# A change to a kernel

A Trainium2 kernel in raw Bass. Each change is traced through the code before it is run; then its result is given, and at the end why.

## The inputs

The reference program's inputs, by name, type and shape:

~~~text
L0_attn_x: float32 [16, 256, 128]
L0_attn_Wq: float32 [128, 128]
L0_attn_Wk: float32 [128, 128]
L0_attn_Wv: float32 [128, 128]
L0_ffn_ln1_w: float32 [128]
L0_ffn_ln1_b: float32 [128]
L0_ffn_ln2_w: float32 [128]
L0_ffn_ln2_b: float32 [128]
L0_ffn_w_qkv: float32 [128, 384]
L0_ffn_b_qkv: float32 [384]
L0_ffn_w_o: float32 [128, 128]
L0_ffn_b_o: float32 [128]
L0_ffn_w_gate: float32 [128, 8]
L0_ffn_w1: float32 [8, 128, 512]
L0_ffn_b1: float32 [8, 512]
L0_ffn_w2: float32 [8, 512, 128]
L0_ffn_b2: float32 [8, 128]
L1_attn_P_q: float32 [16, 128, 64]
L1_attn_P_k: float32 [16, 128, 64]
L1_attn_P_v: float32 [16, 128, 64]
L1_attn_P_o: float32 [16, 128, 64]
L1_ffn_gate_w: float32 [16, 128]
L1_ffn_w1: float32 [16, 128, 256]
L1_ffn_w2: float32 [16, 256, 128]
~~~

## The kernel

This version passes the check below. Parts that the changes do not touch are left out, as marked.

~~~python
from contextlib import ExitStack
import concourse.bass as bass
from concourse import mybir
F32 = mybir.dt.float32
F32R = mybir.dt.float32r
BF16 = mybir.dt.bfloat16
I32 = mybir.dt.int32
U32 = mybir.dt.uint32
ALU = mybir.AluOpType
ACT = mybir.ActivationFunctionType
AX = mybir.AxisListType
ds = bass.ds
P = 128
# ... lines 14 to 29 left out
def build(nc, A, out):
    B, S, D = A["L0_attn_x"].shape
    NT = B * S // P
    QT = S // P
    HEADS = 16
    HD = D // HEADS
    GROUPS = 4
    UNITS = 8
    SCALE = 1.0 / float(HD) ** 0.5
    JOBS = 2 * B
# ... lines 40 to 52 left out
    with ExitStack() as ctx:
        def sb(name, shape, dt=F32, into=ctx):
            return into.enter_context(nc.sbuf_tensor(name, shape, dt))
        s = {n: ctx.enter_context(nc.semaphore(n)) for n in SEMAPHORES}
        rows_sent = [ctx.enter_context(nc.semaphore(f"rows_sent{j}")) for j in range(4)]
        m_sent = [ctx.enter_context(nc.semaphore(f"m_sent{j}")) for j in range(4)]
# ... lines 59 to 69 left out
        stats = sb("stats", [P, NT, 6])
        st = sb("st", [P, 6, NT])
        ident = sb("ident", [P, P])
        identb = sb("identb", [P, P], BF16)
        ones = sb("ones", [P, P])
        before = sb("before", [P, P])
        tri0 = sb("tri0", [P, 4, P], BF16)
        tri1 = sb("tri1", [P, 2, 2 * P], BF16)
        wo = sb("wo", [P, D])
        lnw = sb("lnw", [P, 4])
        bqk = sb("bqk", [P, 2])
        bv = sb("bv", [P, D])
# ... lines 82 to 88 left out
        xs = [sb(f"xs{a}", [P, QT, D]) for a in range(2)]
        xT = [sb(f"xT{a}", [P, S]) for a in range(2)]
# ... lines 91 to 134 left out
        with ExitStack() as first:
            nat = [sb(f"nat{a}", [P, 4, S], F32R, first) for a in range(2)]
            rows = [sb(f"rows{j}", [P, GROUPS, 2, S], F32R, first) for j in range(4)]
            va = [sb(f"va{j}", [P, QT, HEADS, 32], F32, first) for j in range(4)]
            negm = [sb(f"negm{a}", [P, QT, HEADS], F32, first) for a in range(2)]
            mT = [sb(f"mT{a}", [HEADS, S], F32R, first) for a in range(2)]
            probs = sb("probs", [P, 2, 4, S], F32, first)
            ctxT = sb("ctxT", [P, 4, S], F32, first)
            rec = sb("rec", [P, 2 * HEADS], F32, first)
            o = sb("o", [P, QT, D], F32, first)
            oT = sb("oT", [P, S], F32, first)
        for p in range(2):
            ex[p]["g"] = sb(f"eg{p}", [P, 4, HALF])
        U = [sb(f"U{p}", [P, 4, S]) for p in range(2)]
        EX0 = [sb(f"EX0{p}", [P, 4, P]) for p in range(2)]
        EX1 = [sb(f"EX1{p}", [P, 4, S]) for p in range(2)]
        DG = [sb(f"DG{p}", [P, 2, 4, P]) for p in range(2)]
        nm = [sb(f"nm{p}", [P, 2, 4]) for p in range(2)]
        den = [sb(f"den{p}", [P, QT, HEADS]) for p in range(2)]
        num = [sb(f"num{p}", [P, QT, HEADS]) for p in range(2)]
        share = [sb(f"share{p}", [P, QT, HEADS]) for p in range(2)]
        O1 = sb("O1", [P, HEADS * DV])
        O1T = sb("O1T", [P, HEADS // 2, P])
        ps = ctx.enter_context(nc.psum_tensor("ps", [P, 8, 512], F32))
        ps_s, ps_t, ps_pv, ps_m = ps[:, 0:2, :], ps[:, 2:4, :], ps[:, 4:6, :], ps[:, 6:8, :]
        LAYER = [dict(E=E0, src=YN), dict(E=E1, src=XN)]
        def flat(ap):
            return ap.rearrange("p a d -> p (a d)")
        block = ctx.enter_context(nc.Block())
        @block.sync
        def _(sp):
# ... lines 166 to 169 left out
            loads = [(wraw[:, i, :], A[n]) for i, n in enumerate(("L0_attn_Wq", "L0_attn_Wk", "L0_attn_Wv"))]
            loads += [(wqkv[1][:, :, :], A["L0_ffn_w_qkv"].rearrange("d (t e) -> d t e", t=3)), (wo[:, :], A["L0_ffn_w_o"])]
            loads += [(lnw[:, i:i + 1], A[n].rearrange("(d a) -> d a", a=1))
                      for i, n in enumerate(("L0_ffn_ln1_w", "L0_ffn_ln1_b", "L0_ffn_ln2_w", "L0_ffn_ln2_b"))]
            loads += [(bqk[:, t:t + 1], A["L0_ffn_b_qkv"][t * D:(t + 1) * D].rearrange("(e a) -> e a", a=1)) for t in range(2)]
            loads += [(bv[:, :], A["L0_ffn_b_qkv"][2 * D:3 * D].rearrange("(a e) -> a e", a=1).broadcast_to([P, D])),
# ... lines 176 to 178 left out
            for dst, src in loads:
                sp.dma_start(dst, src).then_inc(s["w_loaded"], 16)
            assert len(loads) == W_LOADS
            for dst, n in ((praw, "L1_attn_P_q"), (kraw, "L1_attn_P_k"), (oraw, "L1_attn_P_o")):
                sp.dma_start(dst[:, :, :], A[n].rearrange("h d k -> d h k")).then_inc(s["p_loaded"], 16)
            sp.dma_start(Pv[:, :].rearrange("d (h v) -> d h v", h=HEADS), A["L1_attn_P_v"].rearrange("h d v -> d h v")).then_inc(s["p_loaded"], 16)
            sp.wait_ge(s["zero_ready"], 1)
            for table, n in ((xg[0], ROWS0), (xg[1], ROWS1)):
                v = table[0:n, :].rearrange("(p r) c -> p (r c)", p=P)
# ... lines 188 to 204 stand in the diff
            def attention(pas):
                q0 = JOBS // 8 * pas
                stage(pas, q0, 0)
                stage(pas, q0, 1)
                if pas == 0:
                    sp.wait_ge(s["rows_init"], 12)
                send_rows(q0, 0)
                stage(pas, q0, 2)
                send_rows(q0, 1)
# ... lines 214 to 229 stand in the diff
                        if not (isinstance(i, int) and l == 0):
                            sp.wait_ge(s["rt_turned"], NT // 4 * l + 2 * i)
                        sp.dma_start(xr[p][:, :, :], LAYER[l]["src"][:, ds(8 * i + 4 * p, 4), :]).then_inc(rt_staged[p], 16)
                pair(0)
                with sp.Fori(1, NT // 8) as i:
                    pair(i)
# ... lines 236 to 242 left out
            def load_x(i, p):
                sp.dma_start(ex[p]["x"][:, 0:2, :], xg[0][ds(i * SLOTS, SLOTS), :].rearrange("(k p) d -> p k d", p=P)).then_inc(x_in[p], 16)
            def load_up(e, p):
                sp.dma_start(ex[p]["w1"][:, :], A["L0_ffn_w1"][ds(e, 1), :, :].rearrange("a d f -> d (a f)")).then_inc(up_in[p], 16)
                sp.dma_start(ex[p]["b1"][:, :], b1T[:, ds(e * (F0 // P), F0 // P)]).then_inc(up_in[p], 16)
            def load_down(e, p):
                sp.dma_start(ex[p]["w2"][:, :, :], A["L0_ffn_w2"][ds(e, 1), :, :].rearrange("a (f p) d -> p (a f) d", p=P)).then_inc(down_in[p], 16)
                sp.dma_start(ex[p]["b2"][:, :], A["L0_ffn_b2"][ds(e, 1), :].broadcast_to([P, D])).then_inc(down_in[p], 16)
            def expert_of(i):
                return sp.value_load(emap[0:1, ds(i, 1)], min_val=0, max_val=E0 - 1)
            def store_step(i, p):
                sp.wait_ge(s["e_added"], i + 1)
                sp.dma_start(yg[0][ds(i * SLOTS, SLOTS), :].rearrange("(k p) d -> p k d", p=P), ex[p]["y"][:, 0:2, :]).then_inc(e_stored[p], 16)
# ... lines 256 to 260 left out
            with sp.Fori(0, STEPS0 // 2 - 1) as h:
# ... lines 262 to 274 left out
            def stage1(b, p):
                if not isinstance(b, int):
                    sp.wait_ge(s["u_ready"], 5 * b - 9)
                sp.dma_start(xs[p][:, :, :], XN[:, ds(2 * b, 2), :]).then_inc(xs_staged[p], 16)
            stage1(0, 0)
            stage1(1, 1)
            with sp.Fori(0, B // 2 - 1) as h:
# ... lines 282 to 284 left out
            def load_tokens(e, p):
                sp.dma_start(ex[p]["x"][:, :, :], xg[1][ds(e * CAP, CAP), :].rearrange("(k p) d -> p k d", p=P)).then_inc(x_in[p], 16)
            def load_w1(e, p):
                sp.dma_start(ex[p]["w1"][:, 0:F1], A["L1_ffn_w1"][ds(e, 1), :, :].rearrange("a d f -> d (a f)")).then_inc(up_in[p], 16)
            def load_w2(e, p):
                sp.dma_start(ex[p]["w2"][:, 0:F1 // P, :], A["L1_ffn_w2"][ds(e, 1), :, :].rearrange("a (f p) d -> p (a f) d", p=P)).then_inc(down_in[p], 16)
            def store_expert(e, p):
                sp.wait_ge(s["e_added"], STEPS0 + e + 1)
                sp.dma_start(yg[1][ds(e * CAP, CAP), :].rearrange("(k p) d -> p k d", p=P), ex[p]["y"][:, :, :]).then_inc(e_stored[p], 16)
# ... lines 294 to 314 left out
        def _(pool):
            pool.memset(ident[:, :], 0.0).then_inc(s["ident_zero"], 1)
# ... lines 317 to 334 left out
            for j in range(4):
                pool.memset(rows[j][:, :, 0, :].bitcast(F32), 0.0).then_inc(s["rows_init"], 1)
                pool.memset(rows[j][:, :, 1, :].bitcast(F32), 1.0).then_inc(s["rows_init"], 1)
                pool.memset(va[j][:, :, :, :], 0.0).then_inc(s["ident_zero"], 1)
                pool.wait_ge(s["ident_zero"], 5 + j)
                pool.memset(va[j][:, :, :, HD:HD + 1], 1.0).then_inc(s["rows_init"], 1)
# ... lines 341 to 363 left out
            def diagonal(n, p):
                pool.wait_ge(s["exp0_done"], n + 1)
                if not (isinstance(n, int) and n < 2):
                    pool.wait_ge(s["diag_summed"], n - 1)
                eye = ident[:, :].unsqueeze(1).broadcast_to([P, 4, P])
                pool.tensor_tensor(DG[p][:, 0], EX0[p][:, :, :], eye, ALU.mult).then_inc(s["diag_masked"], 1)
                pool.wait_ge(s["exp1_done"], n + 1)
                pool.tensor_tensor(DG[p][:, 1], EX1[p][:, :, P:2 * P], eye, ALU.mult).then_inc(s["diag_masked"], 1)
            diagonal(0, 0)
            diagonal(1, 1)
            with pool.Fori(1, 2 * B) as h:
# ... lines 375 to 380 left out
        def _(act):
            def root(r):
                act.wait_ge(s["spread_ready"], r + 1)
                act.activation(st[:, 4, :], st[:, 3, :], ACT.Sqrt).then_inc(s["root_ready"], 1)
            act.wait_ge(s["ident_ready"], 1)
            act.activation(identb[:, :], ident[:, :], ACT.Copy).then_inc(s["consts_made"], 1)
# ... lines 387 to 389 left out
            act.activation(PqT[:, :, :], ps_s.rearrange("p b (c d) -> p (b c) d", d=D), ACT.Copy).then_inc(s["pq_copied"], 1)
            act.wait_ge(s["pk_turned"], 1)
            act.activation(PkT[:, :, :], ps_t.rearrange("p b (c d) -> p (b c) d", d=D), ACT.Copy).then_inc(s["pk_copied"], 1)
            act.wait_ge(s["po_turned"], 1)
            act.activation(PoT[:, :, :], ps_m.rearrange("p b (c d) -> p (b c) d", d=D), ACT.Copy).then_inc(s["po_copied"], 1)
            act.wait_ge(s["a_made"], 1)
            act.activation(AH[:, :, :].rearrange("p (c a) d -> p a c d", a=2), ps[:, 0:4, :].rearrange("p (a b) (c d) -> p a (b c) d", a=2, d=D), ACT.Copy, scale=float(DK) ** 0.5).then_inc(s["a_copied"], 1)
            def exps(n, u, skip=False):
                act.wait_ge(s["st_ready"], 8 * n + u + 1)
                if not skip:
                    act.wait_ge(s["pv_done"], 8 * n + u - 1)
                act.activation(probs[:, u % 2, :, :], ps_t.rearrange("p b (g q) -> p (b g) q", g=2), ACT.Exp,
# ... lines 402 to 425 stand in the diff
            act.activation(tmp[:, 1, :], tmp[:, 0, :], ACT.Exp).then_inc(s["odds_ready"], 1)
            attention(1)
            def gelu0(i, p):
                act.wait_ge(s["e_hidden"], i + 1)
                if not isinstance(i, int) or i >= 2:
                    act.wait_ge(s["e_out"], i - 1)
# ... lines 432 to 437 left out
            with act.Fori(1, STEPS0 // 2) as h:
# ... lines 439 to 443 left out
            def copy_u(b, g):
                if not (isinstance(b, int) and b == 0 and g < 2):
                    act.wait_ge(s["s1_ready"], 4 * b + g - 1)
                act.wait_ge(s["u_ready"], 5 * b + g + 2)
                act.activation(U[g % 2][:, :, :], ps_s.rearrange("p b (c q) -> p (b c) q", c=2), ACT.Copy).then_inc(s["u_copied"], 1)
            def exps1(b, g, p):
                n, gp = 4 * b + g, g % 2
                if not (isinstance(b, int) and b == 0 and g < 2):
# ... lines 452 to 458 left out
                for i in range(4):
                    last = act.activation(EX1[gp][:, i, :], ps[:, 3 + i // 2, (i % 2) * S:(i % 2 + 1) * S], ACT.Exp, bias=nm[gp][:, 1, i:i + 1],
                                          accum_out=den[p][:, 1, 4 * g + i:4 * g + i + 1])
                last.then_inc(s["exp1_done"], 1)
            def sequence(b, p):
                if not (isinstance(b, int) and b < 2):
# ... lines 465 to 474 left out
            with act.Fori(1, B // 2) as h:
# ... lines 476 to 481 left out
            with act.Fori(0, E1 // 2) as h:
                for p in range(2):
                    gelu1(2 * h + p, p)
        @block.vector
        def _(dve):
            steps = [0]
            def then(ins):
                steps[0] += 1
# ... lines 490 to 497 stand in the diff
                dve.tensor_tensor(st[:, 1, :], me, mo, ALU.subtract).then_inc(s["dve_step"], 1)
                steps[0] += 2
                then(dve.tensor_tensor(st[:, 2, :], ve, vo, ALU.add))
                then(dve.tensor_scalar(st[:, 0, :], st[:, 0, :], 0.5, None, ALU.mult))
                then(dve.scalar_tensor_tensor(out=st[:, 1, :], in0=st[:, 1, :], scalar=0.25, in1=st[:, 1, :], op0=ALU.mult, op1=ALU.mult))
                then(dve.scalar_tensor_tensor(out=st[:, 2, :], in0=st[:, 2, :], scalar=1.0 / D, in1=st[:, 1, :], op0=ALU.mult, op1=ALU.add))
# ... lines 504 to 512 stand in the diff
            layer_norm(1, XN, YN, "yn_ready", NT)
            dve.wait_ge(s["w_loaded"], 16 * W_LOADS)
            then(dve.tensor_tensor(HB[:, :, :], XN[:, :, :], bo[:, :].unsqueeze(1).broadcast_to([P, NT, D]), ALU.add))
            dve.wait_ge(s["w_turned"], 1)
            dve.tensor_copy(wqkv[0][:, :, :], ps_pv[:, 0, 0:3 * D].rearrange("p (t e) -> p t e", t=3)).then_inc(s["w_turned_copied"], 1)
            dve.tensor_copy(wg[1][:, :], ps_pv[:, 1, 0:E1]).then_inc(s["w_turned_copied"], 1)
            dve.tensor_copy(b1T[:, :], ps_pv[:, 1, E1:E1 + E0 * F0 // P]).then_inc(s["w_turned_copied"], 1)
            dve.wait_ge(s["consts_made"], 9)
            for dst, src in ((rev[:, :], revi[:, :]), (stepf[:, :], stepi[:, :]), (dump[:, :, :], dumpi[:, :, :]), (capb[:, :], capi[:, :])):
                then(dve.tensor_copy(dst, src))
            dve.wait_ge(s["rows_init"], 12)
            def attention(pas):
                q0 = JOBS // 8 * pas
# ... lines 526 to 554 stand in the diff
                    dve.tensor_reduce(negm[p][:, sq, :].rearrange("p (g i) -> p i g", i=4)[:, 2 * ip:2 * ip + 2, 2 * c:2 * c + 2],
# ... lines 556 to 562 stand in the diff
                    dve.wait_ge(s["rec_done"], n + 1)
                    for k in range(QT):
                        wk = ps_m[:, k, :].rearrange("p (c i dg r) -> p c i dg r", c=2, i=4, dg=2)
                        rk = rec[:, 16 * k:16 * k + 16].rearrange("p (c i dg) -> p c i dg", c=2, i=4)
                        ok = o[:, k, :].rearrange("p (c dg i e) -> p c i dg e", i=4, c=2, dg=2)
                        for c in range(2):
                            dve.tensor_tensor(ok[:, c], wk[:, c, :, :, 0:HD], rk[:, c].unsqueeze(3).broadcast_to([P, 4, 2, HD]),
                                              ALU.mult).then_inc(s["o_ready"], 1)
                def add(n):
# ... lines 572 to 608 stand in the diff
            def all_tiles(ap):
                return ap.unsqueeze(1).broadcast_to([P, NT, ap.shape[-1]])
            def all_experts(ap, E):
                return ap.unsqueeze(2).broadcast_to([P, NT, E])
            def route(l):
                L, E = LAYER[l], LAYER[l]["E"]
                r0 = NT // 4 * l
                with dve.Fori(0, NT // 8) as i:
                    for p in range(2):
                        n = r0 + 2 * i + p
                        dve.wait_ge(s["rt_turned"], n + 1)
                        if l == 0:
                            dve.tensor_scalar(rT[p][:, :], ps[:, p, :], lnw[:, 2:3], lnw[:, 3:4], ALU.mult, ALU.add).then_inc(s["rt_copied"], 1)
# ... lines 622 to 624 left out
                        dve.tensor_copy(LG[:, ds(8 * i + 4 * p, 4), 0:E], ps[:, 2 + p, 0:4 * E].rearrange("p (k e) -> p k e", k=4)).then_inc(s["rt_kept"], 1)
# ... lines 626 to 628 left out
                if l == 1:
                    dve.tensor_copy(tmp[:, 0, :], LG[:, :, 0]).then_inc(s["odds_ready"], 1)
                    dve.wait_ge(s["odds_ready"], 4)
                    then(dve.tensor_scalar(tb, ta, 1.0, None, ALU.add))
                    then(dve.reciprocal(lg, tb))
                for k in range(TOP):
                    then(dve.tensor_reduce(top[:, k, :], lg, AX.X, ALU.max))
                    then(dve.tensor_tensor(ta, lg, all_experts(top[:, k, :], E), ALU.is_equal))
                    then(dve.tensor_tensor(ta, ta, revb, ALU.mult))
                    then(dve.tensor_reduce(tj[:, k, :], ta, AX.X, ALU.max))
                    then(dve.tensor_tensor(OH[:, k, :, 0:E], revb, all_experts(tj[:, k, :], E), ALU.is_equal))
                    if k == 0:
                        then(dve.tensor_scalar(ta, OH[:, 0, :, 0:E], -1.0, 1.0, ALU.mult, ALU.add))
                        then(dve.tensor_tensor(lg, lg, ta, ALU.mult))
                        then(dve.scalar_tensor_tensor(out=lg, in0=OH[:, 0, :, 0:E], scalar=-3e38, in1=lg, op0=ALU.mult, op1=ALU.add))
                if l == 0:
                    dve.tensor_tensor(tmp[:, 0, :], top[:, 1, :], top[:, 0, :], ALU.subtract).then_inc(s["odds_ready"], 1)
                dve.tensor_tensor(rk, OH[:, 0, :, 0:E], OH[:, 1, :, 0:E], ALU.add).then_inc(s["sums_ready"], 1)
# ... lines 647 to 652 left out
                while k < NT:
                    dve.tensor_copy(b[:, 0:k, :], a[:, 0:k, :]).then_inc(s["dve_step"], 1)
                    steps[0] += 1
                    then(dve.tensor_tensor(b[:, k:NT, :], a[:, k:NT, :], a[:, 0:NT - k, :], ALU.add))
                    a, b, k = b, a, 2 * k
                then(dve.tensor_tensor(b, a, total, ALU.subtract))
                then(dve.tensor_tensor(rk, within, b, ALU.add))
                if l == 0:
                    then(dve.tensor_scalar(cnt[:, 0, :], a[:, NT - 1, :], float(SLOTS - 1), None, ALU.add))
# ... lines 662 to 716 left out
            def combine(l):
                with dve.Fori(0, NT // 2) as h:
                    for n in range(4):
# ... lines 720 to 724 left out
                        dve.scalar_tensor_tensor(out=x, in0=got[n][:, :], scalar=tw[:, k, ds(2 * h + t, 1)], in1=x,
                                                 op0=ALU.mult, op1=ALU.add).then_inc(s["combined"], 1)
# ... lines 727 to 731 left out
            def turn0(i, p):
# ... lines 733 to 735 left out
                dve.tensor_scalar(ex[p]["xT"][:, 0:SLOTS], ps[:, 4 + p, 0:SLOTS], lnw[:, 2:3], lnw[:, 3:4], ALU.mult, ALU.add).then_inc(s["e_copied"], 1)
            def add0(i, p, h):
# ... lines 738 to 740 left out
                dve.tensor_tensor(ex[p]["y"][:, 0:2, :], ps[:, 6 + p, 0:SLOTS].rearrange("p (k d) -> p k d", k=2),
                                  ex[p]["b2"][:, :].unsqueeze(1).broadcast_to([P, 2, D]), ALU.add).then_inc(s["e_added"], 1)
# ... lines 743 to 756 left out
            def turn_l1(b, p):
                dve.wait_ge(s["u_ready"], 5 * b + 1)
                dve.tensor_copy(xT[p][:, :], ps_s[:, 0, 0:S]).then_inc(s["u_copied"], 1)
# ... lines 760 to 767 left out
            def diagonal(b, g, p):
                n, gp = 4 * b + g, g % 2
                dve.wait_ge(s["diag_masked"], 2 * n + 2)
                dve.tensor_reduce(num[p][:, :, 4 * g:4 * g + 4], DG[gp][:, :, :, :], AX.X, ALU.add).then_inc(s["diag_summed"], 1)
            def shares(b, p):
# ... lines 773 to 775 left out
                dve.wait_ge(s["rec_done"], JOBS + b + 1)
                dve.tensor_tensor(share[p][:, :, :], share[p][:, :, :], num[p][:, :, :], ALU.mult).then_inc(s["share_ready"], 1)
                dve.wait_ge(s["share_ready"], b + 1)
            def weigh(b, k, p):
                dve.wait_ge(s["v1_ready"], 2 * b + k + 1)
                dve.tensor_tensor(O1[:, :].rearrange("p (h v) -> p h v", h=HEADS), ps[:, 5:7, :].rearrange("p b (h v) -> p (b h) v", v=DV),
                                  share[p][:, k, :].unsqueeze(2).broadcast_to([P, HEADS, DV]), ALU.mult).then_inc(s["o1_ready"], 1)
            def copy_o(b, k):
                dve.wait_ge(s["o1_turned"], 2 * b + k + 1)
                dve.tensor_copy(O1T[:, :, :], ps[:, 5:7, :].rearrange("p b (c t) -> p (b c) t", t=P)).then_inc(s["o1_copied"], 1)
            def add_y(b, k):
                dve.wait_ge(s["y_ready"], 2 * b + k + 1)
                x = flat(X[:, ds(2 * b + k, 1), :])
                dve.tensor_tensor(x, ps[:, 7, 0:D], x, ALU.add).then_inc(s["y_added"], 1)
# ... lines 790 to 814 left out
            with dve.Fori(0, B // 2 - 1) as h:
# ... lines 816 to 820 left out
            for k in range(QT):
                weigh(B - 1, k, 1)
                copy_o(B - 1, k)
                add_y(B - 1, k)
            dve.wait_ge(s["y_added"], QT * B)
            def turn1(e, p):
                dve.wait_ge(s["e_turned"], STEPS0 + e + 1)
                dve.tensor_copy(ex[p]["xT"][:, :], ps[:, 0:2, :].rearrange("p b n -> p (b n)")[:, 0:CAP]).then_inc(s["e_copied"], 1)
# ... lines 829 to 833 left out
            with dve.Fori(0, E1 // 2 - 1) as h:
# ... lines 835 to 842 left out
        def _(pe):
            pe.wait_ge(s["ident_ready"], 1)
            pe.wait_ge(s["w_loaded"], 16 * W_LOADS)
            for t in range(3):
                pe.transpose(ps_pv[:, 0, t * D:(t + 1) * D], wraw[:, t, :], ident[:, :])
            pe.transpose(ps_pv[:, 1, 0:E1], wg1raw[:, :], ident[0:E1, 0:E1])
            nb = E0 * F0 // P
            pe.transpose(ps_pv[:, 1, E1:E1 + nb], b1raw[:, :], ident[0:nb, 0:nb]).then_inc(s["w_turned"], 1)
            pe.wait_ge(s["p_loaded"], 64)
            for raw, bank, ready in ((praw, 0, "pq_turned"), (kraw, 2, "pk_turned"), (oraw, 6, "po_turned")):
                for c in range(HEADS // 2):
                    last = pe.transpose(ps[:, bank + c // 4, (c % 4) * D:(c % 4 + 1) * D], raw[:, 2 * c:2 * c + 2, :].rearrange("p a k -> p (a k)"), ident[:, :])
                last.then_inc(s[ready], 1)
            pe.wait_ge(s["pq_copied"], 1)
            pe.wait_ge(s["pk_copied"], 1)
            for h in range(HEADS):
                r = slice(DK * (h % 2), DK * (h % 2) + DK)
                c = 8 * (h % 2) + h // 2
                last = pe.matmul(ps[:, c // 4, (c % 4) * D:(c % 4 + 1) * D], PkT[r, h // 2, :], PqT[r, h // 2, :], start=True, stop=True)
            last.then_inc(s["a_made"], 1)
            pe.wait_ge(s["w_turned_copied"], 3)
            pe.wait_ge(s["po_copied"], 1)
            pe.wait_ge(s["a_copied"], 1)
            def attention(pas):
# ... lines 867 to 875 stand in the diff
                    pe.wait_ge(s["xt_copied"], 4 * q + j + 1)
                    for t in range(2):
                        pe.matmul(ps_m[:, 1, t * S:(t + 1) * S], w[:, t, :], xT[j % 2][:, :], start=True, stop=True)
                    for k in range(QT):
                        last = pe.matmul(ps_m[:, 0, S + k * P:S + (k + 1) * P], xT[j % 2][:, k * P:(k + 1) * P], w[:, 2, :], start=True, stop=True)
                    last.then_inc(s["qkv_done"], 1)
                def scores(n, j, u):
                    c, ip, sq = u // 4, u // 2 % 2, u % 2
                    if not (isinstance(n, int) and n == 0 and u == 0):
                        pe.wait_ge(s["s_reduced"], 8 * n + u)
                    for dg in range(2):
                        for di in range(2):
                            r = slice(32 * (2 * ip + di), 32 * (2 * ip + di) + 31)
                            last = pe.matmul(ps_s[:, di, dg * S:(dg + 1) * S], rows[j][r, 2 * c + dg, 0, sq * P:(sq + 1) * P],
                                             rows[j][r, 2 * c + dg, 1, :], start=True, stop=True)
                    last.then_inc(s["s_ready"], 1)
# ... lines 892 to 898 stand in the diff
                    if not (isinstance(n, int) and n == 0 and u == 0):
                        pe.wait_ge(s["exp_done"], 8 * n + u)
                    for dg in range(2):
                        for di in range(2):
                            r = slice(32 * (2 * ip + di), 32 * (2 * ip + di) + 32)
                            last = pe.matmul(ps_t[:, di, dg * S:(dg + 1) * S], rows[j][r, 2 * c + dg, 1, kt * P:(kt + 1) * P],
                                             rows[j][r, 2 * c + dg, 0, :], start=True, stop=True)
                    last.then_inc(s["st_ready"], 1)
                def values(n, j, u):
                    c, ip, kt = u // 4, u // 2 % 2, u % 2
                    pe.wait_ge(s["exp_done"], 8 * n + u + 1)
                    for x in range(4):
                        di, dg = x // 2, x % 2
# ... lines 912 to 987 stand in the diff
                def pair(i):
                    for p in range(2):
                        n = r0 + 2 * i + p
                        pe.wait_ge(rt_staged[p], 16 * (NT // 8 * l + i) + 16)
                        if not (isinstance(i, int) and l == 0):
                            pe.wait_ge(s["rt_kept"], r0 + 2 * i)
                        for k in range(4):
                            last = pe.transpose(ps[:, p, k * P:(k + 1) * P], xr[p][:, k, :], ident[:, :])
# ... lines 996 to 1001 left out
                with pe.Fori(1, NT // 8) as i:
# ... lines 1003 to 1009 left out
            pe.wait_ge(s["h_added"], B)
# ... lines 1011 to 1015 left out
            def turn(i, p, h):
                pe.wait_ge(x_in[p], 16 * h + 16)
                if not isinstance(i, int) or i >= 2:
                    pe.wait_ge(s["e_copied"], i - 1)
                for k in range(2):
                    last = pe.transpose(ps[:, 4 + p, k * P:(k + 1) * P], ex[p]["x"][:, k, :], ident[:, :])
                last.then_inc(s["e_turned"], 1)
            def hidden(i, p, h):
                pe.wait_ge(up_in[p], 32 * h + 32)
                pe.wait_ge(s["e_copied"], i + 1)
                if not isinstance(i, int) or i >= 2:
                    pe.wait_ge(s["e_gelu"], i - 1)
                for f in range(F0 // P):
                    last = pe.matmul(ps[:, 2 * p + f // 2, (f % 2) * SLOTS:(f % 2 + 1) * SLOTS], ex[p]["w1"][:, f * P:(f + 1) * P],
                                     ex[p]["xT"][:, 0:SLOTS], start=True, stop=True)
                last.then_inc(s["e_hidden"], 1)
            def result(i, p, h):
                pe.wait_ge(down_in[p], 32 * h + 32)
                pe.wait_ge(s["e_gelu"], i + 1)
                if not isinstance(i, int) or i >= 2:
# ... lines 1036 to 1041 left out
            turn(0, 0, 0)
# ... lines 1043 to 1060 left out
            def turn_x1(b, p, h):
                if not (isinstance(b, int) and b == 0):
                    pe.wait_ge(s["u_copied"], 5 * b)
                pe.wait_ge(xs_staged[p], 16 * (JOBS // 4) + 16 * h + 16)
# ... lines 1065 to 1091 left out
            def turn_o(b, k):
                pe.wait_ge(s["o1_ready"], 2 * b + k + 1)
                for c in range(HEADS // 2):
                    last = pe.transpose(ps[:, 5 + c // 4, (c % 4) * P:(c % 4 + 1) * P], O1[:, c * P:(c + 1) * P], ident[:, :])
                last.then_inc(s["o1_turned"], 1)
# ... lines 1097 to 1192 left out
~~~

## The check

Each version is built for the chip and then run in the instruction-level simulator with its race detector on. The run must end, and the outputs must be finite and agree with the reference within bounds. A version can fail by a data race, a semaphore race, a deadlock, NaN or inf, wrong values, a read of memory that it has not written, or a refusal by the build. The simulator fills memory that was never written with NaN and refuses most reads of bytes that still belong to an earlier tile. The race detector takes semaphore waits and drains, with what follows from them, as order. Queue order serves between TensorE's matmuls and transposes, except in the row-tile case below; on another engine it does not order a compute instruction's write after an earlier compute instruction's read, whatever the distance. It also counts as data races, when nothing orders them, two engines on one PSUM bank and 32-partition quadrant, reads included; two matmuls from different row tiles of one tiling mode into one bank and quadrant; and two Pool instructions in which different Q7 cores both read or both write the same 16 partitions, the cores being counted from each operand's start partition. A wait on an engine's compute instruction covers its earlier compute instructions. Most reads of SBUF or PSUM bytes last written under another tensor's name are refused, padding included.

## Change 1, to the kernel above

~~~diff
--- before.py
+++ after.py
@@ -188,17 +188,20 @@
                 for c in range(0, n, 2048):
                     sp.dma_start(v[:, c:c + 2048], zeros[:, :]).then_inc(s["tables_zeroed"], 16)
             def stage(pas, q, j):
+                q, j = q + j // 4, j % 4
                 src = (YN, XN)[pas]
                 if not isinstance(q, int) or 4 * q + j >= 2:
                     sp.wait_ge(s["xt_turned"], 4 * q + j - 1)
                 sp.dma_start(xs[j % 2][:, :, :], src[:, ds(8 * q + 2 * j - 2 * B * pas, 2), :]).then_inc(xs_staged[j], 16)
             def send_rows(q, j):
+                q, j = q + j // 4, j % 4
                 sp.wait_ge(s["qk_split"], 16 * q + 4 * j + 4)
                 for g in range(GROUPS):
                     for role, part, side, m in ((0, 2, 0, 1), (0, 1, 1, 1), (1, 0, 0, 2), (2, 2, 0, 2)):
                         sp.dma_start(rows[j][role:P:4, g, side:side + m, :].bitcast(F32),
                                      nat[j % 2][32 * g:32 * g + 32, part:part + m, :].bitcast(F32)).then_inc(rows_sent[j], 16)
             def send_m(q, j):
+                q, j = q + j // 4, j % 4
                 sp.wait_ge(s["m_copied"], 4 * q + j + 1)
                 for g in range(GROUPS):
                     sp.dma_start(rows[j][31:P:32, g, 0, :].bitcast(F32), mT[j % 2][4 * g:4 * g + 4, :].bitcast(F32)).then_inc(m_sent[j], 16)
@@ -214,16 +217,19 @@
                 stage(pas, q0, 3)
                 send_rows(q0, 2)
                 send_m(q0, 0)
-                send_m(q0, 1)
+                def job(q, j, more):
+                    send_m(q, j + 1)
+                    if more >= 4:
+                        stage(pas, q, j + 4)
+                    if more >= 3:
+                        send_rows(q, j + 3)
                 last = q0 + JOBS // 8 - 1
-                with sp.Fori(q0, last) as q:
-                    for j in range(4):
-                        stage(pas, q + 1, j)
-                        send_rows(q + (j + 3) // 4, (j + 3) % 4)
-                        send_m(q + (j + 2) // 4, (j + 2) % 4)
-                send_rows(last, 3)
-                send_m(last, 2)
-                send_m(last, 3)
+                job(q0, 0, 4)
+                with sp.Fori(q0, last - 1) as q:
+                    for j in range(1, 5):
+                        job(q, j, 4)
+                for j, more in ((1, 4), (2, 4), (3, 4), (4, 3), (5, 2), (6, 1)):
+                    job(last - 1, j, more)
             def route(l):
                 def pair(i):
                     for p in range(2):
@@ -402,24 +408,27 @@
                                scale=SCALE).then_inc(s["exp_done"], 1)
             def attention(pas):
                 q0 = JOBS // 8 * pas
-                def quad(q, first=False):
-                    for j in range(4):
-                        n = 4 * q + j
-                        for u in range(UNITS):
-                            exps(n, u, first and j == 0 and u < 2)
-                        act.wait_ge(s["pv_done"], 8 * n + 8)
-                        if not (first and j == 0):
-                            act.wait_ge(s["ct_turned"], n)
-                        act.activation(ctxT[:, :, :], ps_pv.rearrange("p b (c q) -> p (b c) q", c=2), ACT.Copy).then_inc(s["ct_copied"], 1)
-                        if pas == 0:
-                            act.wait_ge(s["ot_turned"], n + 1)
-                            act.activation(oT[:, :], ps_s[:, 1, 0:S], ACT.Copy).then_inc(s["ot_copied"], 1)
-                start = q0
+                def copy_o(n):
+                    act.wait_ge(s["ot_turned"], n + 1)
+                    act.activation(oT[:, :], ps_m[:, 0, 0:S], ACT.Copy).then_inc(s["ot_copied"], 1)
+                def job(n, first=False, new=False):
+                    for u in range(UNITS):
+                        exps(n, u, new and u < 2)
+                        if pas == 0 and not first and u == UNITS - 2:
+                            copy_o(n - 1)
+                    act.wait_ge(s["pv_done"], 8 * n + 8)
+                    if not new:
+                        act.wait_ge(s["ct_turned"], n)
+                    act.activation(ctxT[:, :, :], ps_pv.rearrange("p b (c q) -> p (b c) q", c=2), ACT.Copy).then_inc(s["ct_copied"], 1)
+                n0 = 4 * q0
+                job(n0, True, pas == 0)
+                with act.Fori(q0, q0 + JOBS // 8 - 1) as q:
+                    for j in range(1, 5):
+                        job(4 * q + j)
+                for n in range(n0 + JOBS // 2 - 3, n0 + JOBS // 2):
+                    job(n)
                 if pas == 0:
-                    quad(0, True)
-                    start = 1
-                with act.Fori(start, q0 + JOBS // 8) as q:
-                    quad(q)
+                    copy_o(n0 + JOBS // 2 - 1)
             attention(0)
             root(2)
             act.wait_ge(s["odds_ready"], 1)
@@ -490,8 +499,9 @@
                 ins.then_inc(s["dve_step"], 1)
                 dve.wait_ge(s["dve_step"], steps[0])
             def layer_norm(r, src, dst, ready, done):
-                with dve.Fori(0, NT) as t:
-                    dve.bn_stats(flat(stats[:, ds(t, 1), :]), flat(src[:, ds(t, 1), :])).then_inc(s["stats_taken"], 1)
+                with dve.Fori(0, NT // 8) as h:
+                    for k in range(8):
+                        dve.bn_stats(flat(stats[:, ds(8 * h + k, 1), :]), flat(src[:, ds(8 * h + k, 1), :])).then_inc(s["stats_taken"], 1)
                 dve.wait_ge(s["stats_taken"], NT * (r + 1))
                 me, mo, ve, vo = (stats[:, :, k] for k in (1, 4, 2, 5))
                 dve.tensor_tensor(st[:, 0, :], me, mo, ALU.add).then_inc(s["dve_step"], 1)
@@ -504,9 +514,11 @@
                 dve.tensor_scalar(st[:, 3, :], st[:, 2, :], EPS, None, ALU.add).then_inc(s["spread_ready"], 1)
                 dve.wait_ge(s["root_ready"], r + 1)
                 then(dve.reciprocal(st[:, 5, :], st[:, 4, :]))
-                with dve.Fori(0, NT) as t:
-                    dve.tensor_scalar(flat(dst[:, ds(t, 1), :]), flat(src[:, ds(t, 1), :]), st[:, 0, ds(t, 1)], st[:, 5, ds(t, 1)],
-                                      ALU.subtract, ALU.mult).then_inc(s[ready], 1)
+                with dve.Fori(0, NT // 8) as h:
+                    for k in range(8):
+                        t = 8 * h + k
+                        dve.tensor_scalar(flat(dst[:, ds(t, 1), :]), flat(src[:, ds(t, 1), :]), st[:, 0, ds(t, 1)], st[:, 5, ds(t, 1)],
+                                          ALU.subtract, ALU.mult).then_inc(s[ready], 1)
                 dve.wait_ge(s[ready], done)
             dve.wait_ge(s["x_loaded"], 64)
             layer_norm(0, X, XN, "xn_ready", NT)
@@ -526,29 +538,30 @@
                 def turn(n, p):
                     dve.wait_ge(s["xt_turned"], n + 1)
                     if pas == 1:
-                        dve.tensor_copy(xT[p][:, :], ps_m[:, 0, 0:S]).then_inc(s["xt_copied"], 1)
+                        dve.tensor_copy(xT[p][:, :], ps_m[:, 1, 0:S]).then_inc(s["xt_copied"], 1)
                     else:
-                        dve.tensor_scalar(xT[p][:, :], ps_m[:, 0, 0:S], lnw[:, 0:1], lnw[:, 1:2], ALU.mult, ALU.add).then_inc(s["xt_copied"], 1)
-                def split(n, j):
-                    p = j % 2
-                    dve.wait_ge(s["qkv_done"], n + 1)
-                    for t, (hi, lo) in enumerate(((2, 0), (1, 3))):
-                        src = ps_m[:, 1, t * S:(t + 1) * S]
-                        if pas == 1:
-                            dve.tensor_copy(nat[p][:, hi, :], src).then_inc(s["qk_split"], 1)
-                            dve.wait_ge(s["qk_split"], 4 * n + 2 * t + 1)
-                            dve.tensor_tensor(nat[p][:, lo, :], src, nat[p][:, hi, :].bitcast(F32), ALU.subtract).then_inc(s["qk_split"], 1)
-                        else:
-                            dve.tensor_scalar(nat[p][:, hi, :], src, bqk[:, t:t + 1], None, ALU.add).then_inc(s["qk_split"], 1)
-                            dve.wait_ge(s["qk_split"], 4 * n + 2 * t + 1)
-                            dve.scalar_tensor_tensor(out=nat[p][:, lo, :], in0=src, scalar=bqk[:, t:t + 1], in1=nat[p][:, hi, :].bitcast(F32),
-                                                     op0=ALU.add, op1=ALU.subtract).then_inc(s["qk_split"], 1)
+                        dve.tensor_scalar(xT[p][:, :], ps_m[:, 1, 0:S], lnw[:, 0:1], lnw[:, 1:2], ALU.mult, ALU.add).then_inc(s["xt_copied"], 1)
+                def split(n, j, t):
+                    p, hi, lo = j % 2, (2, 1)[t], (0, 3)[t]
+                    if t == 0:
+                        dve.wait_ge(s["qkv_done"], n + 1)
+                    src = ps_m[:, 1, t * S:(t + 1) * S]
+                    if pas == 1:
+                        dve.tensor_copy(nat[p][:, hi, :], src).then_inc(s["qk_split"], 1)
+                        dve.wait_ge(s["qk_split"], 4 * n + 2 * t + 1)
+                        dve.tensor_tensor(nat[p][:, lo, :], src, nat[p][:, hi, :].bitcast(F32), ALU.subtract).then_inc(s["qk_split"], 1)
+                    else:
+                        dve.tensor_scalar(nat[p][:, hi, :], src, bqk[:, t:t + 1], None, ALU.add).then_inc(s["qk_split"], 1)
+                        dve.wait_ge(s["qk_split"], 4 * n + 2 * t + 1)
+                        dve.scalar_tensor_tensor(out=nat[p][:, lo, :], in0=src, scalar=bqk[:, t:t + 1], in1=nat[p][:, hi, :].bitcast(F32),
+                                                 op0=ALU.add, op1=ALU.subtract).then_inc(s["qk_split"], 1)
+                def keep_v(n, j):
                     vsrc = ps_m[:, 0, S:2 * S].rearrange("p (k h e) -> p k h e", k=QT, h=HEADS)
                     for k in range(QT):
                         if pas == 1:
-                            dve.tensor_copy(va[j][:, k, :, 0:HD], vsrc[:, k]).then_inc(s["v_copied"], 1)
+                            dve.tensor_copy(va[j % 4][:, k, :, 0:HD], vsrc[:, k]).then_inc(s["v_copied"], 1)
                         else:
-                            dve.tensor_tensor(va[j][:, k, :, 0:HD], vsrc[:, k], bv[:, :].rearrange("p (h e) -> p h e", h=HEADS), ALU.add).then_inc(s["v_copied"], 1)
+                            dve.tensor_tensor(va[j % 4][:, k, :, 0:HD], vsrc[:, k], bv[:, :].rearrange("p (h e) -> p h e", h=HEADS), ALU.add).then_inc(s["v_copied"], 1)
                 def reduce(n, p, u):
                     c, ip, sq = u // 4, u // 2 % 2, u % 2
                     dve.wait_ge(s["s_ready"], 8 * n + u + 1)
@@ -556,7 +569,7 @@
                                       ps_s.rearrange("p b (g k) -> p b g k", g=2), AX.X, ALU.max, negate=True).then_inc(s["s_reduced"], 1)
                 def copy_m(n, p):
                     dve.wait_ge(s["m_turned"], n + 1)
-                    dve.tensor_copy(mT[p][:, :], ps_s[0:HEADS, 0, 0:S]).then_inc(s["m_copied"], 1)
+                    dve.tensor_copy(mT[p][:, :], ps_m[0:HEADS, 0, S:2 * S]).then_inc(s["m_copied"], 1)
                 def normalise(n):
                     dve.wait_ge(s["ct_turned"], n + 1)
                     dve.reciprocal(rec[:, :], ps_m.rearrange("p b (k r) -> p (b k) r", r=32)[:, :, HD]).then_inc(s["rec_done"], 1)
@@ -572,37 +585,52 @@
                     if pas == 0:
                         dve.wait_ge(s["wo_done"], n + 1)
                         h = HB[:, ds(2 * n, 2), :]
-                        dve.tensor_tensor(h, ps_s[:, 1, S:2 * S].rearrange("p (k d) -> p k d", k=QT), h, ALU.add).then_inc(s["h_added"], 1)
+                        dve.tensor_tensor(h, ps_m[:, 0, S:2 * S].rearrange("p (k d) -> p k d", k=QT), h, ALU.add).then_inc(s["h_added"], 1)
                     else:
                         dve.wait_ge(s["o_ready"], 4 * n + 4)
                         x = X[:, ds(2 * n - 2 * B, 2), :]
                         dve.tensor_tensor(x, x, o[:, :, :], ALU.add).then_inc(s["x_added"], 1)
                         dve.wait_ge(s["x_added"], n - B + 1)
+                n0 = 4 * q0
                 for j in range(3):
-                    turn(4 * q0 + j, j % 2)
-                    split(4 * q0 + j, j)
+                    turn(n0 + j, j % 2)
+                    split(n0 + j, j, 0)
+                    split(n0 + j, j, 1)
+                    keep_v(n0 + j, j)
                 for j in range(2):
                     for u in range(UNITS):
-                        reduce(4 * q0 + j, j, u)
-                    copy_m(4 * q0 + j, j)
-                def job(q, j, more):
+                        reduce(n0 + j, j, u)
+                    if j == 0:
+                        copy_m(n0, 0)
+                def job(q, j, more, first=False):
                     n, p = 4 * q + j, j % 2
-                    if more >= 2:
-                        for u in range(UNITS):
+                    for u in range(UNITS):
+                        if more >= 2:
                             reduce(n + 2, p, u)
-                            if more >= 3 and u == 1:
+                        if more >= 1 and u == 0:
+                            copy_m(n + 1, 1 - p)
+                        if more >= 3:
+                            if u == 0:
                                 turn(n + 3, 1 - p)
-                            if more >= 3 and u == 3:
-                                split(n + 3, (j + 3) % 4)
-                        copy_m(n + 2, p)
-                    normalise(n)
-                    add(n)
+                            if u in (1, 2):
+                                split(n + 3, j + 3, u - 1)
+                            if u == 3:
+                                keep_v(n + 3, j + 3)
+                        if u == 4 and not first:
+                            normalise(n - 1)
+                            if pas == 1:
+                                add(n - 1)
+                    if pas == 0 and not first:
+                        add(n - 1)
                 last = q0 + JOBS // 8 - 1
+                job(q0, 0, 3, True)
                 with dve.Fori(q0, last) as q:
-                    for j in range(4):
+                    for j in range(1, 5):
                         job(q, j, 3)
-                for j in range(4):
+                for j in range(1, 4):
                     job(last, j, 3 - j)
+                normalise(4 * last + 3)
+                add(4 * last + 3)
             attention(0)
             dve.wait_ge(s["h_added"], B)
             layer_norm(2, HB, YN, "yn_ready", 2 * NT)
@@ -867,9 +895,10 @@
                 q0 = JOBS // 8 * pas
                 n0 = 4 * q0
                 def turn_x(q, j):
+                    q, j = q + j // 4, j % 4
                     pe.wait_ge(xs_staged[j], 16 * q + 16)
                     for k in range(QT):
-                        last = pe.transpose(ps_m[:, 0, k * P:(k + 1) * P], xs[j % 2][:, k, :], ident[:, :])
+                        last = pe.transpose(ps_m[:, 1, k * P:(k + 1) * P], xs[j % 2][:, k, :], ident[:, :])
                     last.then_inc(s["xt_turned"], 1)
                 def project(q, j):
                     w = wqkv[1 - pas]
@@ -892,7 +921,7 @@
                 def turn_m(n, p):
                     pe.wait_ge(s["s_reduced"], 8 * n + 8)
                     for k in range(QT):
-                        last = pe.transpose(ps_s[0:HEADS, 0, k * P:(k + 1) * P], negm[p][:, k, :], ident[:, :])
+                        last = pe.transpose(ps_m[0:HEADS, 0, S + k * P:S + (k + 1) * P], negm[p][:, k, :], ident[:, :])
                     last.then_inc(s["m_turned"], 1)
                 def scores_t(n, j, u):
                     c, ip, kt = u // 4, u // 2 % 2, u % 2
@@ -912,76 +941,90 @@
                         last = pe.matmul(ps_pv[32 * x:32 * x + 32, c, ip * S:(ip + 1) * S], va[j][:, kt, 4 * (2 * c + dg) + 2 * ip + di, :],
                                          probs[:, u % 2, x, :], start=(kt == 0), stop=(kt == 1))
                     last.then_inc(s["pv_done"], 1)
-                def turn_c(n, consumed):
+                def turn_c(n):
                     pe.wait_ge(s["ct_copied"], n + 1)
-                    pe.wait_ge(s["qk_split"], 4 * consumed)
-                    pe.wait_ge(s["v_copied"], 2 * consumed)
                     for k in range(QT):
                         for blk in range(4):
                             last = pe.transpose(ps_m[:, k, blk * P:(blk + 1) * P], ctxT[:, blk, k * P:(k + 1) * P], ident[:, :])
                     last.then_inc(s["ct_turned"], 1)
-                def output(n):
+                def turn_o(n):
                     pe.wait_ge(s["o_ready"], 4 * n + 4)
                     for k in range(QT):
-                        last = pe.transpose(ps_s[:, 1, k * P:(k + 1) * P], o[:, k, :], ident[:, :])
+                        last = pe.transpose(ps_m[:, 0, k * P:(k + 1) * P], o[:, k, :], ident[:, :])
                     last.then_inc(s["ot_turned"], 1)
+                def output(n):
                     pe.wait_ge(s["ot_copied"], n + 1)
                     for k in range(QT):
-                        last = pe.matmul(ps_s[:, 1, S + k * P:S + (k + 1) * P], oT[:, k * P:(k + 1) * P], wo[:, :], start=True, stop=True)
+                        last = pe.matmul(ps_m[:, 0, S + k * P:S + (k + 1) * P], oT[:, k * P:(k + 1) * P], wo[:, :], start=True, stop=True)
                     last.then_inc(s["wo_done"], 1)
-                def job(q, j, more):
+                def projected(n):
+                    pe.wait_ge(s["qk_split"], 4 * n)
+                    pe.wait_ge(s["v_copied"], 2 * n)
+                def job(q, j, more, first=False):
                     n, p = 4 * q + j, j % 2
-                    first = isinstance(n, int) and n == 0
-                    pe.wait_ge(m_sent[j], 64 * q + 64)
+                    pe.wait_ge(m_sent[j % 4], 64 * (q + j // 4) + 64)
                     if more >= 2:
                         pe.wait_ge(rows_sent[(j + 2) % 4], 256 * (q + (j + 2) // 4) + 256)
-                        pe.wait_ge(s["m_copied"], n + 2)
-                        if pas == 0 and not first:
-                            pe.wait_ge(s["h_added"], n)
                     for u in range(UNITS):
-                        scores_t(n, j, u)
+                        scores_t(n, j % 4, u)
                         if more >= 2:
                             scores(n + 2, (j + 2) % 4, u)
                         if u:
-                            values(n, j, u - 1)
-                        elif not first:
+                            values(n, j % 4, u - 1)
+                        elif not (first and pas == 0):
                             pe.wait_ge(s["ct_copied"], n)
-                        if more >= 3 and u == 1:
-                            if not first:
-                                pe.wait_ge(s["o_ready"], 4 * n)
-                            turn_x(q + (j + 3) // 4, (j + 3) % 4)
-                        if more >= 3 and u == 3:
-                            project(q + (j + 3) // 4, (j + 3) % 4)
-                    values(n, j, UNITS - 1)
-                    if more >= 2:
-                        turn_m(n + 2, p)
-                    if more < 3:
-                        pe.wait_ge(s["o_ready"], 4 * n)
-                    turn_c(n, n + 4 if more >= 3 else n0 + JOBS // 2)
-                    if pas == 0:
-                        output(n)
+                        if u == 0 and more >= 1:
+                            if first:
+                                projected(n0 + 3)
+                            elif pas == 0 and not (isinstance(n, int) and n == 1):
+                                pe.wait_ge(s["h_added"], n - 1)
+                            elif pas == 1 or not isinstance(n, int):
+                                pe.wait_ge(s["o_ready"], 4 * n - 4)
+                            turn_m(n + 1, 1 - p)
+                            if more >= 3:
+                                turn_x(q, j + 3)
+                        if u == 1 and more >= 3:
+                            pe.wait_ge(s["m_copied"], n + 2)
+                            project(q, j + 3)
+                        if not first:
+                            if u == 4:
+                                projected(n + 4 if more >= 3 else n0 + JOBS // 2)
+                                pe.wait_ge(s["m_copied"], n + 2 if more >= 1 else n + 1)
+                                turn_c(n - 1)
+                            if pas == 0 and u == 6:
+                                turn_o(n - 1)
+                            if pas == 0 and u == 7:
+                                output(n - 1)
+                    values(n, j % 4, UNITS - 1)
                 for j in range(3):
                     if j:
-                        pe.wait_ge(s["qk_split"], 4 * (n0 + j))
-                        pe.wait_ge(s["v_copied"], 2 * (n0 + j))
+                        projected(n0 + j)
                     turn_x(q0, j)
                     project(q0, j)
+                projected(n0 + 3)
                 for j in range(2):
                     pe.wait_ge(rows_sent[j], 256 * q0 + 256)
-                    if j:
-                        pe.wait_ge(s["m_copied"], n0 + j)
                     for u in range(UNITS):
                         scores(n0 + j, j, u)
-                    turn_m(n0 + j, j)
+                    if j == 0:
+                        turn_m(n0, 0)
                 last = q0 + JOBS // 8 - 1
+                pe.wait_ge(s["m_copied"], n0 + 1)
+                job(q0, 0, 3, True)
+                with pe.Fori(q0, last) as q:
+                    for j in range(1, 5):
+                        job(q, j, 3)
+                for j in range(1, 4):
+                    job(last, j, 3 - j)
+                n = 4 * last + 3
                 if pas == 0:
-                    for j in range(4):
-                        job(0, j, 3)
-                with pe.Fori(q0 + 1 - pas, last) as q:
-                    for j in range(4):
-                        job(q, j, 3)
-                for j in range(4):
-                    job(last, j, 3 - j)
+                    pe.wait_ge(s["h_added"], n)
+                else:
+                    pe.wait_ge(s["o_ready"], 4 * n)
+                turn_c(n)
+                if pas == 0:
+                    turn_o(n)
+                    output(n)
             def route(l):
                 L, E = LAYER[l], LAYER[l]["E"]
                 r0 = NT // 4 * l
~~~

### Trace

1. The hunks in order:
 - SP helpers: `stage`, `send_rows` and `send_m` fold `j` above 3 into `q`.
 - SP loop: job n now does `send_m(n+1)`, `stage(n+4)`, `send_rows(n+3)`.
 - ACT: `copy_o(n-1)` runs after `exps(n,6)` and reads bank 6, columns 0:S.
 - `layer_norm`: both loops unrolled by 8.
 - DVE helpers: `turn` reads bank 7; `split` is cut in two; `keep_v` is separate; `copy_m` and `add` read bank 6, columns S:2S.
 - DVE job n: reduces n+2, copies m of n+1, turns and splits n+3, normalises and adds n-1.
 - PE: `turn_x` to bank 7, `turn_m` to bank 6, `turn_c(n-1)` to banks 6 and 7 at u=4, `turn_o` and `output` to bank 6 at u=6 and 7. Waits are rearranged around `projected`, `m_copied` and `h_added`.

2. SP indices. `job(q0,0,4)` sends m of n0+1, stages n0+4 and sends rows of n0+3. The loop covers j=1..4, and the tail on `last-1` runs j=1..6: stages end at j=7, rows at 4+3=7, m at 6+1=7. The PE thresholds `64 * (q + j // 4) + 64` and `256 * (q + (j + 2) // 4) + 256` match. With j=4 the row wait is index 2 of quad q+1, which is job 4q+6. Counts close.

3. Are rows, `nat`, `va` and `mT` reused too early? `send_rows(n+3)` overwrites the slot of n-1. It waits for `split(n+3)`, which waits for `qkv_done` from PE job n, after every `scores_t(n-1)`; the tensor engine page of the Trainium skill states that MATMULs complete in program order. `keep_v(n+3)` sits behind the same wait. `nat` slot n+1 was released by the PE's `rows_sent` wait in job n-1. `copy_m(n+1)` follows `m_turned` n+2, after the PE's `m_sent` wait of n-1. All close.

4. Does `negm` hold? `turn_m(n+1)` reads slot 1-p while `reduce(n+2)` writes slot p. The next writer of 1-p, `reduce(n+3)`, waits for a `scores` issued after that `turn_m`. Closed.

5. Deadlock, middle job n. PE u=0 needs `s_reduced` 8n+16, given by DVE job n-1. It then issues `turn_m(n+1)` and `turn_x(n+3)`, and DVE u=0 consumes both. PE u=1 takes `m_copied` n+2 and projects; DVE splits at u=1 and 2 and keeps v at u=3. PE u=4 needs only those, then `turn_c(n-1)`; DVE normalises. PE u=6 needs `s_reduced` 8n+22, that is `reduce(n+2,5)` after the normalise, which is already fed. `turn_o` feeds `copy_o(n-1)`, placed after `exps(n,6)`, whose `st_ready` 8n+7 and `pv_done` 8n+5 precede. `output` at u=7 then has its `ot_copied`. No cycle.

6. Are banks 6 and 7 ordered at the start? In the prologue `projected(n0 + j)` guards each `turn_x`, and `projected(n0 + 3)` the first `turn_m`. Job n0 waits `m_copied` n0+1. Job 1 of pass 0 has `h_added` 0, no guard, but `turn_m(2)` waits `s_reduced` 24, and `reduce(2,7)` follows `split(3)` and `keep_v(3)` on DVE. Closed.

7. The middle trips. Bank 6 was last read by `add(n-2)` at the end of DVE job n-1, and `pe.wait_ge(s["h_added"], n - 1)` covers it (`add(n-2)` brings `h_added` to n-1). In pass 1 `o_ready` 4n-4 covers `normalise(n-2)`. Before `turn_c(n-1)`, `projected(n + 4)` and `m_copied` n+2 cover the splits, v copies and m copy. `copy_o` and `output` are chained by `ot_copied`. Closed while `more` is at least 1.

8. The last trips: `for j in range(1, 4): job(last, j, 3 - j)` gives `more` 2, 1, 0. The guard of step 7 stands under `if u == 0 and more >= 1:`, so the job with j=3 skips it. Does something else order `turn_c(n-1)` there after `add(n-2)`, with n = 4·last+3?
 - `add(n-2)` reads `ps_m[:, 0, S:2 * S]` after `wo_done` n-1, from `output(n-2)` at u=7 of PE job n-1.
 - PE job n then runs `scores_t` and `values`, which wait on `exp_done`; the ACT `exps` wait only on `st_ready` and `pv_done`.
 - `ct_copied` n comes from ACT after `pv_done` and `ct_turned` n-1. No DVE add is in that chain.
 - `m_sent` and `m_copied` n+1 rest on `copy_m(n)`, at u=0 of DVE job n-1. `add(n-2)` comes after that job's whole u loop.
 - `projected(n0 + JOBS // 2)` was met earlier, and there is no `scores`, hence no `s_reduced` wait, when `more` is 0.
 Nothing waits for `h_added` n-1. `turn_c(n-1)` writes all of bank 6, including the columns that `add(n-2)` reads. The first `h_added` wait, `pe.wait_ge(s["h_added"], n)`, stands after this job, and `turn_o` with its `o_ready` wait comes at u=6, after the write.

9. Pass 1 has the same hole. In job n with `more` 0, `turn_c(n-1)` overwrites banks 6 and 7, which `normalise(n-2)` reads at u=4 of DVE job n-1. The `o_ready` 4n-4 wait is under the skipped branch, pass 1 has no `turn_o`, and job n-1 (`more` 1) has no `scores`. The removed lines `if more < 3:` / `pe.wait_ge(s["o_ready"], 4 * n)` went with it.

10. Remaining places. `o` and `rec`: in pass 0 the next `normalise` waits for `ct_turned` behind the PE's `o_ready` wait; in pass 1 `add` waits `o_ready` 4n+4 and `x_added`. `oT` is rewritten only after `ot_turned` n+1, behind the previous `output`. The `layer_norm` slices stay disjoint and keep the `stats_taken` total, NT counts per round. Operands: ACT, DVE and PE only on PSUM; transposes of fp32 with unit steps. These close.

11. Ranking. Steps 8 and 9 are missing orders, not cycles. Eight score steps separate the accesses, so the values are likely still right in time, but no semaphore chain joins the DVE read of bank 6 to the PE write. The PSUM page of the Trainium skill asks for a semaphore guard by bank and quadrant, and the detector counts order by waits. The hole of step 8 does not depend on the schedule and is met first, at the end of pass 0. Forecast: a data race on PSUM bank 6 between `add(n-2)` and `turn_c(n-1)` in the last job.

Verdict before the run: it fails with a data race (chance of passing: 5 in 100).

### Result

The version failed with a data race.

~~~text
PsumBankConflict: PSUM bank conflict (core 0): PE WRITE(ps) and the earlier DVE READ(ps) both use PSUM bank 6, partitions 0-31, and nothing orders them: the earlier instruction is DVE instruction #492 and engine PE is only synchronized with DVE instructions through #491.
Prior Instruction I-4275 : DVE TensorTensor wait:S[wo_done]>=14 out=[dt.float32@HB_set+3328:[[4096, 128], [1, 256]]] in=[dt.float32@ps_set+3328:[[4096, 128], [1, 256]], dt.float32@HB_set+3328:[[4096, 128], [1, 256]]] op=AluOpType.add  update:S[h_added]++1
Current Instruction I-7690 :  PE Matmult wait:S[ct_copied]>=15 out=[dt.float32@ps_set+3072:[[4096, 128], [1, 128]]] in=[dt.float32@ident_set:[[128, 128], [1, 128]], dt.float32@ctxT_set:[[1024, 128], [1, 128]]] start_tensor_calc=True stop_tensor_calc=True is_transpose=True tile_size=(128, 128) tile_position=(0, 0) 
~~~

## Trying a fix

Step 8 found it: `wo_done` >= 14 and `HB` offset 3328 = 13 * 256 name `add(13)`; `ct_copied` >= 15 names `turn_c(14)`, in job 15 with `more` 0. Step 9 is the same slip in pass 1. Guarding the `turn_c` call mends both.

~~~diff
--- before.py
+++ after.py
@@ -991,4 +991,9 @@
                                 projected(n + 4 if more >= 3 else n0 + JOBS // 2)
                                 pe.wait_ge(s["m_copied"], n + 2 if more >= 1 else n + 1)
+                                if more == 0:
+                                    if pas == 0:
+                                        pe.wait_ge(s["h_added"], n - 1)
+                                    else:
+                                        pe.wait_ge(s["o_ready"], 4 * n - 4)
                                 turn_c(n - 1)
                             if pas == 0 and u == 6:
~~~

`add(n-2)` raises `h_added` to n-1, and `normalise(n-2)` raises `o_ready` to 4n-4, so both reads precede the transposes. Neither wait closes a cycle: the reads need only `wo_done` n-1 or `ct_turned` n-1, given in PE job n-1. The next increments of both counts follow this `turn_c(n-1)`, so no semaphore race arises. The remaining risk is a fault in pass 1 or beyond that the early stop hid. Chance of passing: 88 in 100.

The patched version passed the check.

The pass confirms that the wait before `turn_c(n-1)` cures the reported fault, and no later check failed; neither branch was tested alone, and the patched version was not run on a chip. In the job with `more` 0 the wait holds `turn_c(n-1)`, and the PE work after it, until that earlier read is done. The forecast's "need only" is too narrow: `copy_m(n)` precedes both reads on DVE, but its `m_turned` comes from PE job n-1 too.

## Why change 1 failed

The rule is the PSUM page's: two engines on one bank and quadrant need a semaphore order. Before the change `add` in pass 0 read bank 1, and `turn_c` had `pe.wait_ge(s["o_ready"], 4 * n)` when `more < 3`. That page reports an error and wrong data when accesses overlap, and transposes of blk 2 and 3 overwrite the columns that `add` reads. A chip is exposed; whether timing spares it was not run.

The trace in hindsight. Step 8 decided it. Step 11 is false in "Eight score steps separate the accesses": `output(13)` comes after `scores_t` at u=7 of job 14, and `turn_c(14)` after `scores_t` at u=4 of job 15, so five stand between. Its "likely still right" was not run. Step 6 overstates one detail without effect on the verdict: `projected(n0 + j)` stands under `if j:`, so it does not guard the first `turn_x(q0, 0)`. Step 5's "PE u=4 needs only those" is too narrow, also without effect: `scores(n+2)` at u=4 waits for `s_reduced` 8n+20 as well, from `reduce(n+2,3)`, which DVE issues before `keep_v(n+3)`. Step 9's fault, `normalise(29)` against `turn_c(30)` at n = 31, holds in the code, but the failing run stopped before it. The patched version waits there for `o_ready` 4·31-4 = 120 = 4·29+4. Its pass agrees with the closures of the places it shares, in the simulator.

To carry over. When a software-pipelined job moves a PSUM write to a later iteration, check the drain jobs separately: where a bank guard stands under a condition such as `more >= 1`, a job that skips it and writes the bank after another engine's access still needs that order, from a wait of its own or from another chain of waits.
